# A change to a kernel

A Trainium2 kernel in Tile. Each change is traced through the code before it is run; then its result is given, and at the end why.

## The inputs

From the reference program:

~~~python
kernel_name = 'mk_seq_postln_d2_jaxref_r4_9bc4da'
~~~

The reference program's inputs, by name, type and shape:

~~~text
L0_attn_data: float32 [4, 1024, 1024]
L0_attn_weight: float32 [1024, 1024]
L0_attn_mask: int32 [1024, 1024]
L0_ffn_weight: float32 [1024, 1024]
L0_ffn_bias: float32 [1024]
L0_ffn_lora_A: float32 [3, 16, 1024]
L0_ffn_lora_B: float32 [3, 1024, 16]
L0_ffn_lora_start_indices: int32 [4]
L1_attn_Win: float32 [128, 1024]
L1_attn_bin: float32 [128]
L1_attn_ln1_w: float32 [4, 128]
L1_attn_ln1_b: float32 [4, 128]
L1_attn_phz_re: float32 [4, 128]
L1_attn_phz_im: float32 [4, 128]
L1_attn_lc_re: float32 [4, 128]
L1_attn_lc_im: float32 [4, 128]
L1_attn_sc_lin: float32 [4, 128]
L1_attn_ln2_w: float32 [4, 128]
L1_attn_ln2_b: float32 [4, 128]
L1_attn_W1: float32 [4, 512, 128]
L1_attn_b1: float32 [4, 512]
L1_attn_W2: float32 [4, 128, 512]
L1_attn_b2: float32 [4, 128]
L1_attn_lnl_w: float32 [128]
L1_attn_lnl_b: float32 [128]
L1_attn_Wout: float32 [1024, 128]
L1_attn_bout: float32 [1024]
L1_ffn_W: float32 [1024, 1024]
L1_ffn_b: float32 [1024]
L1_ffn_A: float32 [8, 16, 1024]
L1_ffn_B: float32 [8, 1024, 16]
L1_ffn_router_W: float32 [8, 1024]
L1_ffn_router_b: float32 [8]
~~~

## The kernel

This version passes the check below. Parts that the changes do not touch are left out, as marked.

~~~python
from contextlib import ExitStack
from functools import partial
import concourse.bass as bass
import concourse.tile as tile
from concourse import mybir
from concourse._compat import with_exitstack
from concourse.bass import ds
from concourse.masks import make_identity
F32 = mybir.dt.float32
I32 = mybir.dt.int32
AF = mybir.ActivationFunctionType
ALU = mybir.AluOpType
AX = mybir.AxisListType
PSUM = bass.MemoryType.PSUM
P = 128
NB = 4
S = 1024
D = 1024
NT = NB * S // P
TB = S // P
KC = D // P
HF = 512
BLK = 32
N_LORA, R0 = 3, 16
N_EXP, R1 = 8, 16
LORA_SCALE0 = 1.0
LORA_SCALE1 = 2.0
Q_START, Q_STOP = 179, S - 1
DEPTH, DIM, DFF = 4, 128, 512
FC = DFF // P
# ... lines 31 to 36 stand in the diff
COL = {n: i * DEPTH for i, n in enumerate(_NAMES)}
COL["b1"] = len(_NAMES) * DEPTH
COL["bin"] = COL["b1"] + DEPTH * FC
# ... lines 40 to 43 left out
def block_kernel(
# ... lines 45 to 64 left out
    b3_d: bass.AP,
    rw_d: bass.AP,
    rb_d: bass.AP,
# ... lines 68 to 74 stand in the diff
    small = ctx.enter_context(tc.tile_pool(name="small", bufs=2))
    sb = ctx.enter_context(tc.tile_pool(name="sb", bufs=1))
    def dram(name, shape):
        return tc.dram_tile(shape, F32, name=name)
    a1_s = dram("a1_s", [KC, P, D])
    a3_s = dram("a3_s", [KC, P, D])
    a0q_s = dram("a0q_s", [7, 2, P, 4, HU])
    a1q_s = [dram(f"a1q{b}_s", [7, 2, P, 4, HU]) for b in range(NB)]
    a3q_s = [dram(f"a3q{b}_s", [7, P, 4, HF]) for b in range(NB)]
    lo_s = [dram(f"lo{i}_s", [P, D]) for i in range(4)]
    win_s = dram("win_s", [P, KC, DIM])
    wout_s = dram("wout_s", [P, D])
    bias3_s = dram("bias3_s", [1, D])
    mw_s = [dram(f"mw{l}_s", [P, 2 * DFF]) for l in range(DEPTH)]
    ct_s = [dram(f"ct{l}_s", [P, S]) for l in range(DEPTH)]
    sn_s = [dram(f"sn{l}_s", [P, S]) for l in range(DEPTH)]
    x2_s = [[dram(f"x2_{g}_{i}_s", [P, 2, 4, HU]) for i in range(2)] for g in range(NU)]
    x3_s = [dram(f"x3_{g}_s", [P, 2, 2, 2, 4, P]) for g in range(NU)]
    blocks = const.tile([P, P], F32, name="blocks")
    G.memset(blocks, 0.0)
    for i in range(P // BLK):
        G.memset(blocks[ds(i * BLK, BLK), ds(i * BLK, BLK)], 1.0)
    ident = const.tile([P, P], F32, name="ident")
    make_identity(nc, ident)
    ones = const.tile([P, P], F32, name="ones")
    G.memset(ones, 1.0)
    cen = const.tile([P, P], F32, name="cen")
    V.tensor_scalar(cen, ident, -1.0 / DIM, None, ALU.add)
    avg_d = const.tile([P, 32], F32, name="avg_d")
    G.memset(avg_d, 1.0 / D)
    avg_c = const.tile([P, 32], F32, name="avg_c")
    G.memset(avg_c, 1.0 / DIM)
# ... lines 107 to 114 left out
    rad = const.tile([P, DEPTH], F32, name="rad")
    g1i = const.tile([P, DEPTH], F32, name="g1i")
    g2i = const.tile([P, DEPTH], F32, name="g2i")
# ... lines 118 to 120 left out
    bias1c = const.tile([P, KC], F32, name="bias1c")
    boutc = const.tile([P, KC], F32, name="boutc")
    csc = const.tile([P, DEPTH, P], F32, name="csc")
    sel = const.tile([P, NB], F32, name="sel")
    own = const.tile([P, N_EXP], F32, name="own")
    rw = const.tile([P, KC, N_EXP], F32, name="rw")
    rb = const.tile([P, N_EXP], F32, name="rb")
    def big(name, shape, tag, bufs):
        return sb.tile(shape, F32, name=name, tag=tag, bufs=bufs)
    def half_tile(name):
        return big(name, [P, U], "act", 8)
# ... lines 132 to 144 left out
    mmp = ctx.enter_context(tc.tile_pool(name="ps_mm", bufs=4, space=PSUM))
# ... lines 146 to 151 left out
        return mmp.tile([P, U], F32, name="mm", tag="mm")
    def spot(name):
        return pcp.tile([P, U], F32, name=name, tag="pc")
    def centre_rows(w, n, out=None):
        out = w if out is None else out
        rs = small.tile([P, 1], F32, name="crow", tag="crow", bufs=4)
        k = w.shape[0]
        A.activation(w, w, AF.Identity, accum_out=rs[:k])
        V.tensor_scalar(rs[:k], rs[:k], 1.0 / n, None, ALU.mult)
        V.tensor_scalar(out, w, rs[:k], None, ALU.subtract)
    def rstd_rows(sums, n, avg, tag):
        seg = n // 4
        ps = stat(tag, S // 4)
        for j in range(4):
            T.matmul(
                ps[ds(32 * j, 32), :seg], lhsT=avg, rhs=sums[:, ds(j * seg, seg)],
                start=True, stop=True, tile_position=(0, 32 * j),
            )
        sd = small.tile([P, S // 4], F32, name="sd", tag=tag, bufs=1)
        A.activation(sd[:, :seg], ps[:, :seg], AF.Sqrt, bias=eps)
        V.reciprocal(sd[:, :seg], sd[:, :seg])
        return sd, seg
    def spread(dst, sd, seg):
        for j in range(4):
            G.partition_broadcast(
                dst[:, ds(j * seg, seg)], sd[32 * j : 32 * j + 1, :seg], channels=P
            )
    mark = [None]
    def prep_lora(a_d, b_d, ka, kb, n):
        at = rank("at_raw")
# ... lines 182 to 197 left out
    startf = small.tile([P, 4], F32, name="startf", bufs=1)
    V.tensor_copy(startf, starts)
    need = small.tile([P, 1], F32, name="need", bufs=1)
    G.memset(need, 2.0)
    for row, n in ((R0, 1), (2 * R0, 2), (64, 0), (64 + R0, 1), (64 + 2 * R0, 2)):
        G.affine_select(
            out=need, in_=need, compare_op=ALU.is_ge, fill=2.0 + n,
            base=row - 1, pattern=[[0, 1]], channel_multiplier=-1,
        )
    for b in range(NB):
        le = small.tile([P, 4], F32, name="le")
        V.tensor_scalar(le, startf, float(b), None, ALU.is_le)
        cnt = small.tile([P, 1], F32, name="cnt")
        V.tensor_reduce(cnt, le, AX.X, ALU.add)
# ... lines 212 to 214 left out
    braw = small.tile([2 * KC, P], F32, name="braw", bufs=1)
    nc.sync.dma_start(braw[:KC, :], bias1_d.rearrange("o (c p) -> (o c) p", p=P))
    nc.sync.dma_start(braw[KC:, :], bout_d.rearrange("o (c p) -> (o c) p", p=P))
    btp = stat("sd", 2 * KC)
    T.transpose(btp, braw, ident[: 2 * KC, : 2 * KC])
    bcol = small.tile([P, 2 * KC], F32, name="bcol", bufs=1)
    V.tensor_copy(bcol, btp)
    def centre_cols(dst, src):
        tot = stat("sd", KC)
        T.matmul(tot, lhsT=ones, rhs=src, start=True, stop=True)
        m = small.tile([P, 1], F32, name="mcol")
        V.tensor_reduce(m, tot, AX.X, ALU.add)
        V.tensor_scalar(m, m, 1.0 / D, None, ALU.mult)
        V.tensor_scalar(dst, src, m, None, ALU.subtract)
# ... lines 229 to 246 stand in the diff
        def put_slot(k, t):
            if len(q.shape) == 5:
                dma(q[k, :, :, c, :].rearrange("o p n -> p o n"),
                    t.rearrange("p (o n) -> p o n", n=HU))
            else:
                dma(q[k, :, c, :], t)
        x, y = halves(w[:, 0, :]), halves(w[:, 1, :])
        for k, t in enumerate((x[0], x[1], y[0], y[1], s1, s2, s4)):
            put_slot(k, t)
    def x_tiles():
        return [k8("xT", [P, U // P, 4, P]) for _ in range(2)]
    xT = x_tiles()
    w0 = [None] * KC
    w0p = []
    first = [bank() for _ in range(4)] + [spot("mm") for _ in range(2)]
    def first_x(c):
        return xT[c // 4][:, :, c % 4, :]
    for n, c in enumerate((0, 4, 1, 5, 2, 6, 3, 7)):
        tag, bufs = (("blk", 5), ("h", 2), ("blk", 5), ("blk", 5))[n % 4]
        mk = sb.tile([P, D], I32, name="mk", tag=tag, bufs=bufs)
        nc.sync.dma_start(mk, mask_d[ds(c * P, P), :])
        if c < 4:
            w0p.append(k8("w0", [P, 2, D]))
        w = w0[c] = w0p[c % 4][:, c // 4, :]
        nc.sync.dma_start(w, w0_d[ds(c * P, P), :])
        nc.sync.dma_start(
            first_x(c), xT_d[ds(0, U // P), :, c, :].rearrange("t p n -> p t n")
        )
        rows = small.tile([P, D // BLK], F32, name="rows", tag="rows")
        V.tensor_reduce(rows, mk.rearrange("p (n j) -> p n j", j=BLK), AX.X, ALU.add)
        sums = stat(("sd", "sc")[n % 2], D // BLK)
        T.matmul(sums, lhsT=blocks, rhs=rows, start=True, stop=True)
        keep = small.tile([P, D // BLK, 1], F32, name="keep", tag="keep")
        V.tensor_scalar(keep.rearrange("p n j -> p (n j)"), sums, 0.0, None, ALU.is_gt)
        w3d = w.rearrange("p (n j) -> p n j", j=BLK)
        V.tensor_tensor(w3d, w3d, keep.to_broadcast([P, D // BLK, BLK]), ALU.mult)
        V.tensor_tensor(w[:, ds(c * P, P)], w[:, ds(c * P, P)], ident, ALU.add)
        centre_rows(w, D)
        for o in range(6):
            T.matmul(
# ... lines 287 to 327 stand in the diff
        clock[0] += 1
    def square_in(z, bias, ssum, start):
        s3 = ssum.rearrange("p (t n) -> p t n", n=HU)
        kw = {} if bias is None else dict(bias=bias)
        if start:
            A.activation(s3, z, AF.Square, **kw)
# ... lines 334 to 340 stand in the diff
        spread(rs, sd, seg)
        return rs
    def z_tiles():
        return [k8("z1", [P, 2, 4, HU]) for _ in range(2)]
    def t_tiles(shape):
        return [k8("tt", [P, 2] + shape) for _ in range(2)]
    def moving(z, t):
        return (z[0][0], t[0][1], t[0][0], t[1][0], z[1][1], z[1][0], t[1][1])
# ... lines 349 to 355 stand in the diff
            c21, c22 = z[1][:, 0, cs, :], z[1][:, 1, cs, :]
            for i in range(7):
                w = block("wq", [P, 4, HU])
                nc.sync.dma_start(w, q[SLOTS0[i], p])
                ps = bank().rearrange("p (o n) -> p o n", n=HU)
                for o in range(2):
                    product(ps[:, o, :], lambda c: w[:, c, ds(o * P, P)], ops[i], 4)
                if i == 0:
                    A.copy(c11, ps)
                elif i == 1:
                    V.tensor_tensor(c21, ps, c11, ALU.add)
                elif i == 2:
                    V.tensor_tensor(c12, ps, c21, ALU.add)
                elif i == 3:
                    V.tensor_tensor(c22, ps, c12, ALU.add)
                    V.tensor_tensor(c21, ps, c21, ALU.add)
                elif i == 4:
# ... lines 373 to 382 stand in the diff
        for j in range(2):
            mark[0] = nc.sync.dma_start(
                x[j],
                xT_d[ds(g * (U // P), U // P), :, ds(4 * j, 4), :].rearrange("t p c n -> p t c n"),
# ... lines 387 to 393 stand in the diff
    def mixed(z, t):
        q = [[z[j][:, h] for h in range(2)] for j in range(2)]
        return [
            (lambda a: lambda c: a[:, c, :])(a) for a in moving(q, [[k[:, 0], k[:, 1]] for k in t])
        ]
    def stage0(ops):
# ... lines 400 to 421 stand in the diff
        def after(p, j):
            r4 = norm["rs"].rearrange("p (t o n) -> p t o n", o=1, n=HU)
            r4 = r4.to_broadcast([P, 2, 2, HU])
            y = z[j][:, :, ds(2 * p, 2), :]
            V.tensor_tensor(y, y, r4, ALU.mult)
            for c in range(2 * p, 2 * p + 2):
                k = 4 * j + c
# ... lines 429 to 438 stand in the diff
            win = c4("win")
            nc.sync.dma_start(win, win_s.rearrange("p c n -> p (c n)"))
            ps = bank()
            product(
                ps.rearrange("p (t n) -> p t n", n=HU),
# ... lines 444 to 458 stand in the diff
                if o % 4 == 0:
                    st["y"] = pair("x3")
                y = st["y"][:, o % 4 // 2, ds(o % 2 * U, U)]
# ... lines 462 to 467 stand in the diff
            )
            V.tensor_tensor(y, ps, y, ALU.add)
# ... lines 470 to 484 stand in the diff
                        z[c][:, ds(i * HU, HU)].rearrange("p (m n) -> p m n", n=P),
                    )
                junk = big("sq", [P, U], "sq", 2)
                A.activation(
# ... lines 489 to 504 stand in the diff
        V.tensor_reduce(mx, e, AX.X, ALU.max)
        V.tensor_scalar(e, e, mx, None, ALU.subtract)
        A.activation(e, e, AF.Exp)
        tot = small.tile([P, 1], F32, name="tot", tag="tot")
        V.tensor_reduce(tot, e, AX.X, ALU.add)
        V.reciprocal(tot, tot)
        V.tensor_tensor(e, e, own, ALU.mult)
        mine = small.tile([P, 1], F32, name="mine", tag="mine")
        V.tensor_reduce(mine, e, AX.X, ALU.add)
# ... lines 514 to 520 stand in the diff
        else:
            x = [block("x3", [P, 2, 4, P]) for _ in range(2)]
# ... lines 523 to 532 stand in the diff
        (c11, c12), (c21, c22) = (halves(z[:, m, :]) for m in range(2))
        bl, br = halves(bias3)
        st = small.tile([P, 2, 2], F32, name="st4", tag="st4", bufs=4)
        def squares(m, n):
            sq = big("sq", [P, U], "sq", 2)
            A.activation(
                sq, z[:, m, ds(n * HF, HF)], AF.Square, accum_out=st[:, m, n : n + 1]
            )
        for k in range(7):
            ps = product(bank(), lambda c: ops[k][:, c, :], lambda c: wq[k][:, c, :], 4)
# ... lines 543 to 545 left out
            elif k == 1:
                V.tensor_tensor(c12, ps, c12, ALU.add)
                V.tensor_tensor(c21, ps, c11, ALU.add)
            elif k == 2:
                V.tensor_tensor(c12, ps, c12, ALU.add)
            elif k == 3:
# ... lines 552 to 554 left out
            elif k == 4:
                V.tensor_tensor(c12, ps, c12, ALU.add)
                squares(0, 1)
            elif k == 5:
                V.tensor_tensor(c11, ps, c11, ALU.add)
                squares(0, 0)
# ... lines 561 to 574 stand in the diff
        def start():
            st["a"], st["b"] = aT, b = rank("aT"), rank("b")
            for k in sorted(set(at)):
                nc.sync.dma_start(aT[ds(k, n), :], lo_s[ka][:n, :])
                nc.sync.dma_start(b[ds(k, n), :], lo_s[kb][:n, :])
                V.tensor_scalar(b[ds(k, n), :], b[ds(k, n), :], gate(k), None, ALU.mult)
        def add(c, i, js):
            if c not in st:
                st[c] = w_of(c)
            for j in js:
                k = at[j]
                ps = product(
                    bank(), lambda _: st["a"][ds(k, n), ds((4 * i + c) * P, P)],
                    lambda _: st["b"][ds(k, n), ds(j * HF, HF)], 1,
                )
# ... lines 590 to 600 stand in the diff
            partial(add, c, i, (j,)) for c in range(4) for i in range(2) for j in range(2)
        ]
    def reload(src, c):
        w = pair("w")
# ... lines 605 to 646 stand in the diff
                j, f = divmod(n, FC)
# ... lines 648 to 654 stand in the diff
                    hj = hs[b][:, ds(j * HF, HF)]
                    V.scalar_tensor_tensor(hj, st["o"], b2c[:, l : l + 1], hj, ALU.add, ALU.add)
            for n in items[FC * step : FC * step + FC]:
                j, f = divmod(n, FC)
                a = spot("a_ps")
                T.matmul(
# ... lines 661 to 682 stand in the diff
            w_of or partial(reload, a1_s), 0, 1, NR0, lambda k: sel[ds(k, NR0), b : b + 1],
# ... lines 684 to 713 stand in the diff
    def evict0(o, ps):
        z = z1[o // 4][:, :, o % 4, :]
        A.copy(z, ps.rearrange("p (t n) -> p t n", n=HU))
# ... lines 717 to 722 stand in the diff
            k, wi = 4 * i + c, w[:, i, :]
            mark[0] = nc.sync.dma_start(wi, src[ds(k * P, P), :])
            V.tensor_tensor(wi[:, ds(k * P, P)], wi[:, ds(k * P, P)], ident, ALU.add)
            centre_rows(wi, D)
            G.dma_start(dst[k], wi)
# ... lines 728 to 732 left out
    start, pieces = adapt1(0, lambda c: w1p[c], A.dma_start)
    start()
    for o in (6, 7):
        ps = bank()
        product(
# ... lines 738 to 748 stand in the diff
    nc.sync.dma_start(win3, win_d)
    wr = small.tile([P, KC, 1], F32, name="wr", bufs=1)
    V.tensor_reduce(wr.rearrange("p c o -> p (c o)"), win3, AX.X, ALU.add)
    V.tensor_scalar(wr, wr, 1.0 / DIM, None, ALU.mult)
    V.tensor_tensor(win3, win3, wr.to_broadcast([P, KC, DIM]), ALU.subtract)
    G.dma_start(win_s, win3)
    for dst, src, n in ((binc, cols("bin", 1), 1), (b2c, cols("b2"), DEPTH)):
        cp = stat("sd", DEPTH)
        T.matmul(cp[:, :n], lhsT=cen, rhs=src, start=True, stop=True)
        V.tensor_copy(dst, cp[:, :n])
    def operands0(c):
# ... lines 760 to 766 stand in the diff
    def enter(g, ops, rs):
        stage1(g, ops, rs, a1q_s[g // 2])
    def mw_prep(l):
        def load():
            V.tensor_scalar(csc[:, l, :], cen, col("sc_lin", l), None, ALU.mult)
            st["mw"] = mw = c4("mw_raw")
            nc.sync.dma_start(mw[:, :DFF], mw1_d[l])
            nc.sync.dma_start(mw[:, DFF:].rearrange("p (f n) -> p f n", n=DIM), mw2_d[l])
        def work():
            mw = st["mw"]
            bp = stat("sd", FC)
            for f in range(FC):
                T.matmul(
                    bp[:, f : f + 1], lhsT=mw[:, ds(f * P, P)], rhs=col("ln2_b", l),
# ... lines 781 to 785 left out
            V.tensor_scalar(mw[:, :DFF], mw[:, :DFF], col("ln2_w", l), None, ALU.mult)
            m2 = mw[:, DFF:].rearrange("p (f n) -> p f n", n=DIM)
            mr = small.tile([P, FC, 1], F32, name="mr")
            V.tensor_reduce(mr.rearrange("p f o -> p (f o)"), m2, AX.X, ALU.add)
            V.tensor_scalar(mr, mr, 1.0 / DIM, None, ALU.mult)
            V.tensor_tensor(m2, m2, mr.to_broadcast([P, FC, DIM]), ALU.subtract)
            G.dma_start(mw_s[l], mw)
        st = {}
        return load, work
    def wout_prep():
        def load():
            st["wo"] = wo = c4("wout_raw")
            nc.sync.dma_start(wo, wout_d)
        def work():
            wo = st["wo"]
            op = stat("sd", KC)
            for c in range(KC):
                T.matmul(
# ... lines 804 to 806 left out
            V.tensor_tensor(bcol[:, KC:], bcol[:, KC:], op, ALU.add)
            centre_cols(boutc, bcol[:, KC:])
            V.tensor_scalar(wo, wo, col("lnl_w"), None, ALU.mult)
            centre_rows(wo, D)
            G.dma_start(wout_s, wo)
# ... lines 812 to 817 stand in the diff
        def new(tag, bufs=None):
            return small.tile([P, DEPTH], F32, name=tag, tag=tag, bufs=bufs)
        re, im = cols("phz_re"), cols("phz_im")
        m, t0, t1 = new("m", 1), new("t0"), new("t1")
# ... lines 822 to 824 left out
        V.tensor_scalar(t1, im, -1.0, None, ALU.mult)
        V.tensor_tensor(m, m, t1, ALU.max)
# ... lines 827 to 841 left out
        A.activation(nrm, q, AF.Sqrt)
# ... lines 843 to 858 left out
        for k in range(1, NLV):
            c0, s0, c1, s1 = pc[:, k - 1, :], ps[:, k - 1, :], pc[:, k, :], ps[:, k, :]
# ... lines 861 to 875 left out
        for l in range(DEPTH):
            ct, sn = big("ct", [P, S], "ct", 1), big("sn", [P, S], "sn", 1)
            V.memset(ct[:, 0:1], 1.0)
            V.memset(sn[:, 0:1], 0.0)
            for k in range(NLV):
                n = 1 << k
                ck, sk = pc[:, k, l : l + 1], ps[:, k, l : l + 1]
                lo, hi = ds(0, n), ds(n, n)
                w1t = big("w1t", [P, S], "t", 2)
                V.tensor_scalar(w1t[:, :n], sn[:, lo], sk, None, ALU.mult)
                V.scalar_tensor_tensor(
                    ct[:, hi], ct[:, lo], ck, w1t[:, :n], ALU.mult, ALU.subtract
                )
                w2t = big("w2t", [P, S], "t", 2)
                V.tensor_scalar(w2t[:, :n], ct[:, lo], sk, None, ALU.mult)
                V.scalar_tensor_tensor(
                    sn[:, hi], sn[:, lo], ck, w2t[:, :n], ALU.mult, ALU.add
                )
            G.dma_start(ct_s[l], ct)
            G.dma_start(sn_s[l], sn)
        G.memset(own, 1.0)
        G.affine_select(
            out=own, in_=own, compare_op=ALU.is_ge, fill=0.0,
            base=0, pattern=[[-R1, N_EXP]], channel_multiplier=1,
        )
        G.affine_select(
            out=own, in_=own, compare_op=ALU.is_ge, fill=0.0,
            base=R1 - 1, pattern=[[R1, N_EXP]], channel_multiplier=-1,
        )
        nc.sync.dma_start(rw, rw_d)
        nc.sync.dma_start(rb, rb_d.partition_broadcast(P))
    def last_prep():
        prep_lora(a3_d, b3_d, 2, 3, NR1)
# ... lines 909 to 911 left out
        G.dma_start(bias3_s, b3r)
    for n, (load, work) in enumerate([mw_prep(l) for l in range(DEPTH)] + [wout_prep()]):
        put(35 + 5 * n, load)
        put(39 + 5 * n, work)
    put(33, tables)
# ... lines 917 to 922 stand in the diff
    nxt = load_x(2)
    enter(1, ops, rs)
    for g in range(2, NU):
        ops, rs = stage0(nxt)
        if g + 1 < NU:
            nxt = load_x(g + 1)
        enter(g, ops, rs)
    bias3 = c4("bias3")
    nc.sync.dma_start(bias3, bias3_s.partition_broadcast(P))
    def load_w3(b):
        wq = []
        for k in range(7):
            w = k8("w3q", [P, 4, HF])
            nc.sync.dma_start(w, a3q_s[b][SLOTS1[k]])
            wq.append(w)
        return wq
    pairs = [(g, i) for g in range(NU) for i in range(2)]
    ops = load_x3(0, 0)
    for n, (g, i) in enumerate(pairs):
        if n % 4 == 0:
# ... lines 943 to 951 stand in the diff
    def chunked(w):
        return w.reshape(w.shape[0], KC, P).transpose(2, 1, 0)
    x = g["L0_attn_data"].reshape(NB * S, D)
    p = {k[len("L1_attn_"):]: v for k, v in g.items() if k.startswith("L1_attn_")}
    par = [p[n].T for n in _NAMES]
    par.append(p["b1"].reshape(DEPTH * FC, P).T)
    par += [p[n].reshape(DIM, 1) for n in ("bin", "lnl_w", "lnl_b")]
    arrays = {
        "x": x,
        "xT": x.reshape(NT, P, KC, P).transpose(0, 3, 2, 1),
        "w0": g["L0_attn_weight"].T,
        "mask": g["L0_attn_mask"].T,
        "w1": g["L0_ffn_weight"].T,
# ... lines 965 to 971 left out
        "mw2": p["W2"].reshape(DEPTH, DIM, FC, P).transpose(0, 3, 2, 1),
        "wout": p["Wout"].T,
        "bout": p["bout"].reshape(1, D),
        "w3": g["L1_ffn_W"].T,
        "bias3": g["L1_ffn_b"].reshape(1, D),
        "a3": chunked(g["L1_ffn_A"].reshape(N_EXP * R1, D)),
        "b3": g["L1_ffn_B"].transpose(0, 2, 1).reshape(N_EXP * R1, D),
        "rw": chunked(g["L1_ffn_router_W"]),
        "rb": g["L1_ffn_router_b"].reshape(1, N_EXP),
    }
    return {f"in_{k}_dram": np.ascontiguousarray(v) for k, v in arrays.items()}
def kernel(**inputs):
# ... lines 984 to 987 left out
    args = [
        nc.dram_tensor(n, a.shape, mybir.dt.from_np(a.dtype), kind="ExternalInput").ap()
        for n, a in arrays.items()
    ]
    args.append(nc.dram_tensor("out_0_dram", (NB * S, D), F32, kind="ExternalOutput").ap())
# ... lines 993 to 996 left out
~~~

## The check

Each version is built for the chip and then run in the instruction-level simulator with its race detector on. The run must end, and the outputs must be finite and agree with the reference within bounds. A version can fail by a data race, a semaphore race, a deadlock, NaN or inf, wrong values, a read of memory that it has not written, or a refusal by the build. The simulator fills memory that was never written with NaN and refuses most reads of bytes that still belong to an earlier tile. Tile gives a tile its slot at its first write; tiles of one tag take their slots in the order in which the code first writes them, while other ready work may be reordered; a deadlock over slots is found when the kernel is built. The race detector takes semaphore waits and drains, with what follows from them, as order. Queue order serves between TensorE's matmuls and transposes, except in the row-tile case below; on another engine it does not order a compute instruction's write after an earlier compute instruction's read, whatever the distance. It also counts as data races, when nothing orders them, two engines on one PSUM bank and 32-partition quadrant, reads included; two matmuls from different row tiles of one tiling mode into one bank and quadrant; and two Pool instructions in which different Q7 cores both read or both write the same 16 partitions, the cores being counted from each operand's start partition. A wait on an engine's compute instruction covers its earlier compute instructions. Most reads of SBUF or PSUM bytes last written under another tensor's name are refused, padding included.

## Change 1, to the kernel above

~~~diff
--- before.py
+++ after.py
@@ -31,6 +31,7 @@
 EPS = 1e-5
 U = 512
 NU = NB * S // U
+PRODUCT = 3.7
 HU = U // 2
 LAYER = 13
 _NAMES = ["ln1_w", "ln1_b", "phz_re", "phz_im", "lc_re", "lc_im", "sc_lin", "ln2_w", "ln2_b", "b2"]
@@ -68,7 +69,30 @@
     out_d: bass.AP,
 ):
     nc = tc.nc
-    V, A, G, T = nc.vector, nc.scalar, nc.gpsimd, nc.tensor
+    A, G = nc.scalar, nc.gpsimd
+    ordered = [False]
+    class InOrder:
+        def __init__(self, engine):
+            self.engine, self.last = engine, None
+        def follow(self, ins):
+            if self.last is not None:
+                tc.add_manual_dep(
+                    ins.ins, self.last.ins.name,
+                    mybir.DependencyInfo(
+                        mybir.DependencyClass.NoSync, mybir.DependencyReason.DATA
+                    ),
+                    reason="order",
+                )
+            self.last = ins
+        def __getattr__(self, name):
+            op = getattr(self.engine, name)
+            def call(*args, **kw):
+                ins = op(*args, **kw)
+                if ordered[0]:
+                    self.follow(ins)
+                return ins
+            return call
+    V, T = InOrder(nc.vector), InOrder(nc.tensor)
     NR0 = N_LORA * R0
     NR1 = N_EXP * R1
     const = ctx.enter_context(tc.tile_pool(name="const", bufs=1))
@@ -229,18 +253,32 @@
     centre_cols(bias1c, bcol[:, :KC])
     SLOTS0 = (0, 5, 4, 1, 6, 2, 3)
     SLOTS1 = (0, 5, 4, 1, 3, 2, 6)
-    def left_sums(lo, hi, out, e):
+    def left_sum(k, lo, hi, out):
         s1, s2, s3, s4 = out
-        e.tensor_tensor(s1, lo[1], hi[1], ALU.add)
-        e.tensor_tensor(s2, s1, lo[0], ALU.subtract)
-        e.tensor_tensor(s3, lo[0], lo[1], ALU.subtract)
-        e.tensor_tensor(s4, hi[0], s2, ALU.subtract)
-    def right_sums(lo, hi, out, e):
+        if k == 1:
+            V.tensor_tensor(s1, lo[1], hi[1], ALU.add)
+        elif k == 2:
+            V.tensor_tensor(s2, s1, lo[0], ALU.subtract)
+        elif k == 3:
+            V.tensor_tensor(s3, lo[0], lo[1], ALU.subtract)
+        else:
+            V.tensor_tensor(s4, hi[0], s2, ALU.subtract)
+    def left_sums(lo, hi, out):
+        for k in range(1, 5):
+            left_sum(k, lo, hi, out)
+    def right_sum(k, lo, hi, out):
         t1, t2, t3, t4 = out
-        e.tensor_tensor(t1, lo[1], lo[0], ALU.subtract)
-        e.tensor_tensor(t2, hi[1], t1, ALU.subtract)
-        e.tensor_tensor(t3, hi[1], lo[1], ALU.subtract)
-        e.tensor_tensor(t4, hi[0], t2, ALU.subtract)
+        if k == 1:
+            V.tensor_tensor(t1, lo[1], lo[0], ALU.subtract)
+        elif k == 2:
+            V.tensor_tensor(t2, hi[1], t1, ALU.subtract)
+        elif k == 3:
+            V.tensor_tensor(t3, hi[1], lo[1], ALU.subtract)
+        else:
+            V.tensor_tensor(t4, hi[0], t2, ALU.subtract)
+    def right_sums(lo, hi, out):
+        for k in range(1, 5):
+            right_sum(k, lo, hi, out)
     def halves(w):
         return [w[:, ds(j * HF, HF)] for j in range(2)]
     def store_operands(q, c, w, s1, s2, s4, dma):
@@ -287,41 +325,40 @@
                 first[o].rearrange("p (t n) -> p t n", n=P), lhsT=w[:, ds(o * P, P)],
                 rhs=first_x(c), start=(n == 0), stop=(n == KC - 1),
             )
-    last_pe = [None]
-    def in_turn(ins):
-        if last_pe[0] is not None:
-            tc.add_manual_dep(
-                ins.ins, last_pe[0].ins.name,
-                mybir.DependencyInfo(
-                    mybir.DependencyClass.NoSync, mybir.DependencyReason.DATA
-                ),
-                reason="dense order",
-            )
-        last_pe[0] = ins
     def product(ps, lhs, rhs, n):
         for c in range(n):
             ins = T.matmul(ps, lhsT=lhs(c), rhs=rhs(c), start=(c == 0), stop=(c == n - 1))
-            if c == 0:
-                in_turn(ins)
+            if c == 0 and not ordered[0]:
+                T.follow(ins)
         return ps
     plan = {}
-    taken = {}
     clock = [12]
-    def put(at, *pieces):
-        plan.setdefault(at, []).extend(pieces)
-    def put_in(lo, hi, pieces):
-        n, most = len(pieces), 0
-        while True:
-            free = [k for k in range(lo, hi + 1) for _ in range(most + 1 - taken.get(k, 0))]
-            if len(free) >= n:
-                break
-            most += 1
+    time_pe, time_dve = {}, {}
+    def count(at, pe, dve):
+        time_pe[at] = time_pe.get(at, PRODUCT) + pe
+        time_dve[at] = time_dve.get(at, 0.0) + dve
+    def put(at, piece, pe=0.0, dve=0.0):
+        plan.setdefault(at, []).append(piece)
+        count(at, pe, dve)
+    def put_in(lo, hi, pieces, pe, dve):
+        room = [
+            max(time_pe.get(k, PRODUCT) - time_dve.get(k, 0.0), 0.0) + 0.2
+            for k in range(lo, hi + 1)
+        ]
+        total, done, k, at = sum(room), 0.0, lo, []
         for i, piece in enumerate(pieces):
-            k = free[i * len(free) // n]
-            taken[k] = taken.get(k, 0) + 1
-            put(k, piece)
+            while k < hi and done + room[k - lo] < total * (i + 0.5) / len(pieces):
+                done += room[k - lo]
+                k += 1
+            at.append(k)
+            put(k, piece, pe, dve)
+        return at
     def later(n, piece):
         put(clock[0] + n, piece)
+    adds = []
+    def add_squares():
+        while adds:
+            adds.pop(0)()
     def tick():
         for piece in plan.pop(clock[0], ()):
             piece()
@@ -334,7 +371,7 @@
         else:
             sq = big("sq", [P, U], "sq", 2)
             A.activation(sq.rearrange("p (t n) -> p t n", n=HU), z, AF.Square, **kw)
-            V.tensor_tensor(ssum, ssum, sq, ALU.add)
+            adds.append(lambda: V.tensor_tensor(ssum, ssum, sq, ALU.add))
     def norm_rows(ssum):
         rs = big("rs", [P, U], "rs", 2)
         sd, seg = rstd_rows(ssum, U, avg_d, "sd")
@@ -349,7 +386,7 @@
     def t_out(t, cs=None):
         o = [t[0][:, 0], t[0][:, 1], t[1][:, 0], t[1][:, 1]]
         return o if cs is None else [a[:, cs, :] for a in o]
-    def project(q, ops, z, after):
+    def project(q, ops, z, after, early=None):
         for p in range(2):
             cs = ds(2 * p, 2)
             c11, c12 = z[0][:, 0, cs, :], z[0][:, 1, cs, :]
@@ -373,10 +410,13 @@
                     V.tensor_tensor(c12, ps, c12, ALU.add)
                 elif i == 5:
                     V.tensor_tensor(c11, ps, c11, ALU.add)
-                    after(p, 0)
                 else:
                     V.tensor_tensor(c21, ps, c21, ALU.add)
-                    after(p, 1)
+                if early:
+                    early(p, i)
+                add_squares()
+                if i > 4:
+                    after(p, i - 5)
                 tick()
     def load_x(g):
         x = x_tiles()
@@ -387,7 +427,8 @@
             )
         quarter = [[x[j][:, ds(2 * h, 2)] for h in range(2)] for j in range(2)]
         t = t_tiles([2, 4, P])
-        right_sums(quarter[0], quarter[1], t_out(t), G)
+        for k, at in zip((1, 2, 3, 4), (4, 6, 8, 10)):
+            later(at, partial(right_sum, k, quarter[0], quarter[1], t_out(t)))
         return [
             (lambda a: lambda c: a[:, :, c, :])(a) for a in moving(quarter, [[k[:, 0], k[:, 1]] for k in t])
         ]
@@ -400,22 +441,29 @@
         ssum, z, t = big("ssum", [P, U], "ssum", 2), z_tiles(), t_tiles([4, HU])
         norm = {}
         def after(p, j):
-            cs = ds(2 * p, 2)
             for c in range(2 * p, 2 * p + 2):
                 square_in(z[j][:, :, c, :], None, ssum, p == 0 and j == 0 and c == 0)
-            if j:
-                right_sums(
-                    [z[0][:, h, cs, :] for h in range(2)], [z[1][:, h, cs, :] for h in range(2)],
-                    t_out(t, cs), (G, V)[p],
-                )
-        project(a0q_s, ops, z, after)
+        def early(p, i):
+            cs = ds(2 * p, 2)
+            lo, hi = ([z[j][:, h, cs, :] for h in range(2)] for j in range(2))
+            for k in {4: (3,), 5: (1, 2), 6: (4,)}.get(i, ()):
+                right_sum(k, lo, hi, t_out(t, cs))
+        project(a0q_s, ops, z, after, early)
         later(1, lambda: norm.update(rs=norm_rows(ssum)))
         return mixed(z, t), norm
-    def finish_ln(z, ssum, bias):
-        rs = norm_rows(ssum)
-        for c in range(KC):
-            r = rs if len(z[c].shape) == 2 else rs.rearrange("p (t n) -> p t n", n=HU)
-            V.scalar_tensor_tensor(z[c], z[c], bias[:, c : c + 1], r, ALU.add, ALU.mult)
+    def finish_ln(at, z, ssum, bias, then):
+        st = {}
+        def rows():
+            st["rs"] = norm_rows(ssum)
+        def half(j):
+            for c in range(4 * j, 4 * j + 4):
+                rs = st["rs"]
+                r = rs if len(z[c].shape) == 2 else rs.rearrange("p (t n) -> p t n", n=HU)
+                V.scalar_tensor_tensor(z[c], z[c], bias[:, c : c + 1], r, ALU.add, ALU.mult)
+            then(j)
+        later(at, rows)
+        later(at + 1, partial(half, 0))
+        later(at + 2, partial(half, 1))
     def stage1(g, ops, norm, q):
         ssum = big("ssum", [P, U], "ssum", 2)
         z = [whole("z2", [P, 2, 4, HU]) for _ in range(2)]
@@ -429,10 +477,8 @@
                 square_in(z[j][:, :, c, :], bias1c[:, k : k + 1], ssum, k == 0)
         project(q, ops, z, after)
         chunks = [z[c // 4][:, :, c % 4, :] for c in range(KC)]
-        def finish():
-            finish_ln(chunks, ssum, bias1c)
-            for j in range(2):
-                nc.sync.dma_start(x2_s[g][j], z[j])
+        def finished(j):
+            nc.sync.dma_start(x2_s[g][j], z[j])
         def into():
             if g % 2 == 0:
                 hs[g // 2] = big("h", [P, S], "h", 2)
@@ -444,15 +490,14 @@
                 lambda c: win[:, ds(c * DIM, DIM)], lambda c: chunks[c], KC,
             )
             A.activation(hs[g // 2][:, ds((g % 2) * U, U)], ps, AF.Identity, bias=binc)
-        later(1, finish)
+        finish_ln(1, chunks, ssum, bias1c, finished)
         later(7, into)
     def leave(g):
-        st, z = {}, []
-        def piece(o):
+        st, z = {}, {}
+        def load(o):
             if o == 0:
                 st["w"] = c4("wout")
                 nc.sync.dma_start(st["w"], wout_s)
-                st["sum"] = big("ssum", [P, U], "ssum", 2)
             if g % 2 == 0:
                 y = half_tile("x3")
             else:
@@ -462,6 +507,11 @@
             nc.sync.dma_start(
                 y.rearrange("p (t n) -> p t n", n=HU), x2_s[g][o // 4][:, :, o % 4, :]
             )
+            z[o] = y
+        def piece(o):
+            if o == 0:
+                st["sum"] = big("ssum", [P, U], "ssum", 2)
+            y = z[o]
             ps = product(
                 bank(), lambda _: st["w"][:, ds(o * P, P)],
                 lambda _: hs[g // 2][:, ds((g % 2) * U, U)], 1,
@@ -470,15 +520,13 @@
             square_in(
                 y.rearrange("p (t n) -> p t n", n=HU), boutc[:, o : o + 1], st["sum"], o == 0
             )
-            z.append(y)
             if o == KC - 1:
-                later(2, done)
-        def done():
-            finish_ln(z, st["sum"], boutc)
-            if g % 2 == 0:
+                finish_ln(2, z, st["sum"], boutc, done)
+        def done(j):
+            if g % 2 == 0 and j == 0:
                 qs[g // 2] = small.tile([P, 2, KC], F32, name="qs", tag="qs")
             lo, hi = ((Q_START, U), (0, Q_STOP - U))[g % 2]
-            for c in range(KC):
+            for c in range(4 * j, 4 * j + 4):
                 for i in range(2):
                     nc.sync.dma_start(
                         x3_s[g][:, i, c // 4, :, c % 4, :],
@@ -489,16 +537,20 @@
                     junk[:, lo:hi], z[c][:, lo:hi], AF.Identity,
                     accum_out=qs[g // 2][:, g % 2, c : c + 1],
                 )
-        return [partial(piece, o) for o in range(KC)]
+        return [partial(load, o) for o in range(KC)], [partial(piece, o) for o in range(KC)]
     def route(qs):
-        q = small.tile([P, KC], F32, name="q", tag="q")
-        V.tensor_tensor(q, qs[:, 0, :], qs[:, 1, :], ALU.add)
-        V.tensor_scalar(q, q, 1.0 / (Q_STOP - Q_START), None, ALU.mult)
+        q = small.tile([P, KC, 1], F32, name="q", tag="q")
+        q2 = q.rearrange("p c o -> p (c o)")
+        V.tensor_tensor(q2, qs[:, 0, :], qs[:, 1, :], ALU.add)
+        V.tensor_scalar(q2, q2, 1.0 / (Q_STOP - Q_START), None, ALU.mult)
+        qr = small.tile([P, KC, N_EXP], F32, name="qr", tag="qr")
+        V.tensor_tensor(qr, rw, q.to_broadcast([P, KC, N_EXP]), ALU.mult)
+        qe = small.tile([P, N_EXP], F32, name="qe", tag="qe")
+        V.tensor_reduce(qe, qr.rearrange("p c e -> p e c"), AX.X, ALU.add)
+        return qe
+    def weights(qe):
         lg = stat("sd", N_EXP)
-        for c in range(KC):
-            qr = small.tile([P, P], F32, name="qr", tag="qr")
-            V.tensor_scalar(qr, ones, q[:, c : c + 1], None, ALU.mult)
-            T.matmul(lg, lhsT=qr, rhs=rw[:, c, :], start=(c == 0), stop=(c == KC - 1))
+        T.matmul(lg, lhsT=ones, rhs=qe, start=True, stop=True)
         e = small.tile([P, N_EXP], F32, name="e", tag="e")
         V.tensor_tensor(e, lg, rb, ALU.add)
         mx = small.tile([P, 1], F32, name="mx", tag="mx")
@@ -514,7 +566,7 @@
         g = small.tile([P, 1], F32, name="gate", tag="gate")
         V.tensor_scalar(g, mine, tot, LORA_SCALE1, ALU.mult, ALU.mult)
         return g
-    def load_x3(g, i):
+    def load_x3(g, i, at=None):
         if i:
             x = k8("x3", [P, 2, 2, 4, P])
             x = [x[:, j] for j in range(2)]
@@ -523,10 +575,13 @@
         for j in range(2):
             nc.sync.dma_start(x[j], x3_s[g][:, i, j])
         s12, s4 = (block("s", [P, 2, 4, P]) for _ in range(2))
-        left_sums(
-            [x[0][:, m] for m in range(2)], [x[1][:, m] for m in range(2)],
-            (s12[:, 0], s12[:, 1], x[0][:, 1], s4[:, 0]), G,
-        )
+        lo, hi = ([x[j][:, m] for m in range(2)] for j in range(2))
+        out = (s12[:, 0], s12[:, 1], x[0][:, 1], s4[:, 0])
+        if at is None:
+            left_sums(lo, hi, out)
+        else:
+            for k in range(1, 5):
+                later(at + (k > 2), partial(left_sum, k, lo, hi, out))
         return (x[0][:, 0], s12[:, 1], s12[:, 0], x[0][:, 1], s4[:, 0], x[1][:, 0], x[1][:, 1])
     def stage3(g, i, ops, wq, bias3):
         z = whole("z4", [P, 2, D]) if g or i else pair("z4")
@@ -561,14 +616,17 @@
             else:
                 V.tensor_tensor(c21, ps, c21, ALU.add)
                 squares(1, 0)
+            add_squares()
             tick()
-        for m in range(2):
+        def finish(m):
             r = small.tile([P, 1], F32, name="r4", tag="r4", bufs=4)
             V.tensor_scalar(st[:, m, 1:2], st[:, m, 1:2], 1.0 / D, EPS, ALU.mult, ALU.add)
             A.activation(r, st[:, m, 0:1], AF.Sqrt, bias=st[:, m, 1:2], scale=1.0 / D)
             V.reciprocal(r, r)
             V.tensor_scalar(z[:, m, :], z[:, m, :], r, None, ALU.mult)
             nc.sync.dma_start(out_d[ds(g * U + (2 * i + m) * P, P), :], z[:, m, :])
+        for m in range(2):
+            later(m, partial(finish, m))
     def merge(w_of, ka, kb, n, gate, sums, q, dma):
         st = {}
         at = (0, 64) if n <= 64 else (0, 0)
@@ -590,11 +648,16 @@
                 w = st[c][:, i, ds(j * HF, HF)]
                 V.tensor_tensor(w, w, ps, ALU.add)
             if i and 1 in js:
-                w = st[c]
-                s1, s2, s4 = (half_tile("s") for _ in range(3))
-                x = halves(w[:, 0, :])
-                sums(x, halves(w[:, 1, :]), (s1, s2, x[1], s4), V)
-                store_operands(q, c, w, s1, s2, s4, dma)
+                if c == 3 or not ordered[0]:
+                    operands(c)
+                else:
+                    put(clock[0] + 1, partial(operands, c))
+        def operands(c):
+            w = st[c]
+            out = [half_tile("s") for _ in range(3)]
+            x = halves(w[:, 0, :])
+            sums(x, halves(w[:, 1, :]), (out[0], out[1], x[1], out[2]))
+            store_operands(q, c, w, *out, dma)
         if n <= 64:
             return start, [partial(add, c, i, (0, 1)) for c in range(4) for i in range(2)]
         return start, [
@@ -605,42 +668,50 @@
         for i in range(2):
             nc.sync.dma_start(w[:, i, :], src[4 * i + c])
         return w
-    def channel_rs(h):
-        sq = big("csq", [P, S], "t", 2)
-        A.activation(sq, h, AF.Square)
-        sd, seg = rstd_rows(sq, S, avg_c, "sc")
-        rs = big("crs", [P, S], "t", 2)
-        spread(rs, sd, seg)
-        return rs
     def sequence(b, at):
         st = {}
-        def first(l):
+        def square():
+            st["sq"] = sq = big("csq", [P, S], "t", 2)
+            A.activation(sq, hs[b], AF.Square)
+        def rows():
+            sd, seg = rstd_rows(st["sq"], S, avg_c, "sc")
+            st["rs"] = rs = big("crs", [P, S], "t", 2)
+            spread(rs, sd, seg)
+        def tables_in(l):
             st["ct"], st["sn"] = ct, sn = big("ct", [P, S], "ct", 1), big("sn", [P, S], "sn", 1)
             nc.sync.dma_start(ct, ct_s[l])
             nc.sync.dma_start(sn, sn_s[l])
+        def weights_in(l):
             st["mw"] = big("mw", [P, 2 * DFF], "mw", 1)
             nc.sync.dma_start(st["mw"], mw_s[l])
-            y = channel_rs(hs[b])
+        def normed():
+            st["y"] = y = st["rs"]
             V.tensor_tensor(y, hs[b], y, ALU.mult)
+        def first(l):
+            normed()
+            y = st["y"]
             A.activation(y, y, AF.Silu, bias=col("ln1_b", l), scale=col("ln1_w", l))
-            st["u"] = u = big("u", [P, S], "t", 2)
-            decay = rad[:, l : l + 1].to_broadcast([P, S])
-            V.tensor_tensor(u, ct, y, ALU.mult)
-            V.tensor_tensor_scan(u, decay, u, g1i[:, l : l + 1], ALU.mult, ALU.add)
-            V.tensor_tensor(y, sn, y, ALU.mult)
-            V.tensor_tensor_scan(y, decay, y, g2i[:, l : l + 1], ALU.mult, ALU.add)
-            V.tensor_tensor(u, ct, u, ALU.mult)
-            V.tensor_tensor(y, sn, y, ALU.mult)
+        def scan(l, k):
+            y = st["y"]
+            turn, out = ((st["ct"], big("u", [P, S], "t", 2)), (st["sn"], y))[k]
+            V.tensor_tensor(out, turn, y, ALU.mult)
+            V.tensor_tensor_scan(
+                out, rad[:, l : l + 1].to_broadcast([P, S]), out,
+                (g1i, g2i)[k][:, l : l + 1], ALU.mult, ALU.add,
+            )
+            st[k] = out
+        def joined():
+            u, y = st[0], st[1]
+            V.tensor_tensor(u, st["ct"], u, ALU.mult)
+            V.tensor_tensor(y, st["sn"], y, ALU.mult)
             V.tensor_tensor(u, u, y, ALU.add)
         def convolved(l):
             for j in range(2):
                 js = ds(j * HF, HF)
                 cv = spot("cv")
-                T.matmul(cv, lhsT=csc[:, l, :], rhs=st["u"][:, js], start=True, stop=True)
+                T.matmul(cv, lhsT=csc[:, l, :], rhs=st[0][:, js], start=True, stop=True)
                 V.tensor_tensor(hs[b][:, js], hs[b][:, js], cv, ALU.add)
-        def second(l):
-            st["y"] = y = channel_rs(hs[b])
-            V.tensor_tensor(y, hs[b], y, ALU.mult)
+            square()
         def forward(l, step):
             mw, items = st["mw"], list(range(2 * FC))
             for n in items[FC * step - FC : FC * step]:
@@ -648,7 +719,7 @@
                 if f == 0:
                     st["o"] = accp.tile([P, HF], F32, name="o2", tag="o2")
                 T.matmul(
-                    st["o"], lhsT=mw[:, ds(DFF + f * DIM, DIM)], rhs=st[n],
+                    st["o"], lhsT=mw[:, ds(DFF + f * DIM, DIM)], rhs=st[n, "a"],
                     start=(f == 0), stop=(f == FC - 1),
                 )
                 if f == FC - 1:
@@ -661,22 +732,31 @@
                     a, lhsT=mw[:, ds(f * P, P)], rhs=st["y"][:, ds(j * HF, HF)],
                     start=True, stop=True,
                 )
-                st[n] = s = big("a_sb", [P, HF], "a_sb", 4)
+                st[n, "a"] = s = big("a_sb", [P, HF], "a_sb", 4)
                 A.activation(s, a, AF.Silu, bias=b1c[:, l * FC + f : l * FC + f + 1])
-        def final():
-            y = channel_rs(hs[b])
-            V.tensor_tensor(hs[b], hs[b], y, ALU.mult)
-        layer = LAYER - (b == NB - 1)
+            if step == 2:
+                square()
+        gap = b < NB - 1
+        layer = LAYER - 1 + gap
+        put(at - 1, square)
         for l in range(DEPTH):
             base = at + layer * l
-            put(base, partial(first, l))
-            put(base + 6, partial(convolved, l))
-            put(base + 7, partial(second, l))
-            for step in range(3):
-                put(base + layer - 3 + step, partial(forward, l, step))
-            for k in (6, layer - 3, layer - 2, layer - 1):
-                taken[base + k] = taken.get(base + k, 0) + 1
-        put(at + layer * DEPTH, final)
+            put(base - 3, partial(tables_in, l))
+            put(base, rows, 0.9 + 0.9, 1.6)
+            put(base, partial(weights_in, l))
+            put(base + 1, partial(first, l), 0.0, 1.2)
+            put(base + 2 + gap, partial(scan, l, 0), 0.0, 3.6)
+            put(base + 3 + gap, partial(scan, l, 1), 0.0, 3.6)
+            put(base + 4 + gap, joined, 0.0, 3.6)
+            put(base + 6 + gap, partial(convolved, l), 1.8, 1.4)
+            put(base + 7 + gap, rows, 0.9 + 0.9, 1.6)
+            put(base + 8 + gap, normed, 0.0, 1.2)
+            for step, (pe, dve) in enumerate(((3.5, 0.0), (7.0, 0.75), (3.5, 0.75))):
+                put(base + 9 + gap + step, partial(forward, l, step), pe, dve)
+        def final():
+            V.tensor_tensor(hs[b], hs[b], st["rs"], ALU.mult)
+        put(at + layer * DEPTH, rows, 0.9 + 0.9, 1.6)
+        put(at + layer * DEPTH + 1, final, 0.0, 1.2)
     hs, qs = {}, {}
     def adapt1(b, w_of=None, dma=nc.sync.dma_start):
         return merge(
@@ -684,30 +764,52 @@
             left_sums, a1q_s[b], dma,
         )
     def adapt3(b, lo, hi):
-        gate = {}
+        st = {}
+        def logits():
+            st["qe"] = route(qs[b])
         def weigh():
-            gate[0] = route(qs[b])
+            st["gate"] = weights(st["qe"])
         start, pieces = merge(
-            partial(reload, a3_s), 2, 3, NR1, lambda k: gate[0],
+            partial(reload, a3_s), 2, 3, NR1, lambda k: st["gate"],
             right_sums, a3q_s[b], nc.sync.dma_start,
         )
-        put(lo, weigh)
-        put(lo + 1, start)
-        put_in(lo + 3, hi, pieces)
+        put(lo, logits, 0.0, 0.8)
+        put(lo + 1, weigh, 0.1, 2.0)
+        put(lo + 2, start, 0.0, 0.8)
+        put_in(lo + 4, hi, pieces, 0.9, 1.4)
+    for k in range(28 * NU):
+        g, n = divmod(k, 28)
+        stage, i = n // 14, n % 7
+        count(k, 0.0, (0.0, 0.7, 0.7, 1.4, 0.7, 0.7, 2.1)[i] + 1.4 * (i == 0))
+        if stage:
+            count(k, 0.0, 1.2 * (i > 4))
+        else:
+            count(k, 0.0, (0.0, 0.0, 0.0, 0.0, 0.7, 1.4, 0.7)[i])
+        if n in (15, 29):
+            count(k, 0.9, 0.9)
+        if n in (16, 17, 30, 31):
+            count(k, 0.0, 2.8 * (n > 20))
+        if n in (18, 20, 22, 24):
+            count(k, 0.0, 1.2)
+        if n == 21:
+            count(k, 6.9, 0.0)
+    for k in range(28 * NU, 42 * NU):
+        i = (k - 28 * NU) % 7
+        count(k, 0.0, (2.3, 2.3, 2.1, 2.8, 0.7, 0.7, 0.7)[i])
     for b in range(NB):
         sequence(b, 56 * (b + 1) + 9)
-    for g in range(NU):
-        at = 28 * g + 35
-        taken[at] = taken.get(at, 0) + 1
     for b in range(NB):
         if b:
             start, pieces = adapt1(b)
-            put(56 * b - 5, start)
-            put_in(56 * b - 3, 56 * b + 8, pieces)
+            put(56 * b - 5, start, 0.0, 1.5)
+            put_in(56 * b - 3, 56 * b + 8, pieces, 1.8, 2.8)
         lo, hi, gate = (
-            56 * b + 120 + 2 * (b == 2), 56 * b + 138, 56 * b + 144
+            56 * b + 121 + 2 * (b == 2), 56 * b + 138, 56 * b + 144
         ) if b < NB - 1 else (283, 292, 297)
-        put_in(lo, hi, leave(2 * b) + leave(2 * b + 1))
+        two = [leave(2 * b + k) for k in range(2)]
+        at = put_in(lo, hi, two[0][1] + two[1][1], 0.9, 1.4)
+        for k, load in zip(at, two[0][0] + two[1][0]):
+            put(k - 2, load)
         adapt3(b, gate, gate + (17, 8)[b == NB - 1])
     ssum0 = big("ssum", [P, U], "ssum", 2)
     z1, t1 = z_tiles(), t_tiles([4, HU])
@@ -717,6 +819,7 @@
         square_in(z, None, ssum0, o == 0)
     for o in range(6):
         evict0(o, first[o])
+        add_squares()
     def prep_weight(dst, src, c, tile_of):
         w = tile_of("w")
         for i in range(2):
@@ -738,11 +841,12 @@
             ps.rearrange("p (t n) -> p t n", n=P), lambda c: w0[c][:, ds(o * P, P)], first_x, KC
         )
         evict0(o, ps)
+        add_squares()
         for piece in pieces[4 * (o - 6) : 4 * (o - 5)]:
             piece()
         clock[0] += 1
     quarter = [[z1[j][:, h] for h in range(2)] for j in range(2)]
-    right_sums(quarter[0], quarter[1], t_out(t1), V)
+    right_sums(quarter[0], quarter[1], t_out(t1))
     norm1 = dict(rs=norm_rows(ssum0))
     win = c4("win_raw")
     win3 = win.rearrange("p (c n) -> p c n", n=DIM)
@@ -760,7 +864,7 @@
         w = w0p[c]
         x = halves(w[:, 0, :])
         s1, s2, s4 = (half_tile("s") for _ in range(3))
-        left_sums(x, halves(w[:, 1, :]), (s1, s2, x[1], s4), G)
+        left_sums(x, halves(w[:, 1, :]), (s1, s2, x[1], s4))
         store_operands(a0q_s, c, w, s1, s2, s4, A.dma_start)
     for c in range(4):
         put(15 + 2 * c, partial(operands0, c))
@@ -812,6 +916,7 @@
         st = {}
         return load, work
     def tables():
+        V = nc.vector
         NLV = 10
         pc = small.tile([P, NLV, DEPTH], F32, name="pc", bufs=1)
         ps = small.tile([P, NLV, DEPTH], F32, name="ps", bufs=1)
@@ -917,6 +1022,7 @@
     put(68, last_prep)
     for c in range(4):
         put(72 + 5 * c, partial(prep_weight, a3_s, w3_d, c, pair))
+    ordered[0] = True
     nxt = load_x(1)
     enter(0, mixed(z1, t1), norm1)
     ops, rs = stage0(nxt)
@@ -943,9 +1049,10 @@
             wq = load_w3(g // 2)
         now = ops
         if n + 1 < len(pairs):
-            ops = load_x3(*pairs[n + 1])
+            ops = load_x3(*pairs[n + 1], 2)
         stage3(g, i, now, wq, bias3)
-    assert not plan
+    while plan:
+        tick()
 def _layout(inputs):
     import numpy as np
     g = {k: np.asarray(v) for k, v in inputs.items()}
~~~

### Trace

1. Hunks in order.
- `PRODUCT` is a scheduling number. `InOrder` wraps V and T.
- `left_sum`/`right_sum` split the sums into four pieces, always on V.
- `product` follows T only while `ordered[0]` is false; `put_in` weighs its slots.
- `adds` defers the square additions (tags `sq`, `ssum`).
- `project` gains `early`. `load_x` spreads its sums over +4, +6, +8, +10 (tag of `k8`).
- `finish_ln` runs in three ticks. `leave` splits load from piece (`act`, `pair`).
- `route` is split; its logits come from one matmul with `ones`.
- `load_x3` delays its sums (`blk`). The `stage3` finish is delayed. `merge` delays `operands`.
- `sequence` is split (`t`, `ct`, `sn`, `mw`).
- `adapt3`, the counts and the offsets are new. `tables` uses plain `nc.vector`. `ordered[0] = True` stands before `load_x(1)`. The tail drains `plan`.

2. What does `InOrder` do? Once `ordered[0]` is set, every V instruction outside `tables` and every T instruction has a NoSync edge to the one before it. Such a V instruction that waits for a slot therefore holds back all such V work written later. Any slot that only later V work can free becomes a cycle. ACT and Pool stay free. This is the question to put to each tag.

3. Are the values of `early` right? At i=3, c22 is final; at i=4, c12; at i=5, c11; at i=6, c21. Sum 3 (i=4) is c22 - c12. Sums 1 and 2 (i=5) are c12 - c11 and c22 - t1. Sum 4 (i=6) is c21 - t2. Each reads final data, so the arithmetic matches the removed call.

4. Are the deferred adds complete before `norm_rows`? The last squares of a stage are queued at i=6 of p=1. The next product calls `add_squares()` before its own `tick()`, and `rows` comes at +1 or +2. The additions precede the matmuls that read `ssum`.

5. Is there a cycle on `ssum`, bufs 2? For b=0, `put_in(121, 138, ...)` has room totalling about 47.3, and one piece takes about 2.96. The even batch of `leave` lands at 121, 122, 124, 127, 128, 129, 131, 131. The odd one lands at 132, 132, 133 four times, 134, 136. Stage 1 of g=4 first writes its `ssum` at 131, in the slot freed at 127. The odd sum, at 132, needs the even one, which is read by `rows` at 133. The odd add is emitted in the product of 133 and blocks V there. T must still reach `rows`: the four pieces of 133 fill four `mm` banks, and the product's own bank is emptied by `A.copy`. The `rows` matmuls write a `stat` tile, so T gets there. Tight, but no cycle. b=1 repeats it; for b=2 and 3 no stage holds a sum.

6. Sequence, tag `t`, bufs 2: csq is read by the `rows` matmuls before `u` is written; crs is done at `joined` before the next csq; `u` is done at `convolved` before the next crs. `ct` and `sn` are last read at base+5 (+4 for b=3), and the next `tables_in` is at base+10 (+9 for b=3). `final` comes at 118, 174, 230, 282; the `leave` windows start at 121, 177, 235, 283.

7. Router and tail: b=3 finishes `leave` by 296 and `logits` is at 297. The adapt pieces end at 305, any delayed operand by 306, and `load_w3(3)` comes at 308. `load_x3(6, 0)` is at 301. DRAM writes precede their reads. The new matmul sums `qe` over 128 partitions through `ones`, as the eight old ones did.

8. `blk`, bufs 5 by the `mk` line: with i=0 current, four are held (x0, x1, s12, s4) and the next s12 takes the fifth. The next s4 is written in the tick of product 3; the current s12 was last read by product 2. That wait points backwards, so it closes.

9. Now the `k8` tag in the start-up. Who holds tiles at clock 14, when `nxt = load_x(1)` is traced? `w0p` has four tiles (`k8("w0", [P, 2, D])`), `z1` two and `t1` two: eight. `z1` and `t1` are operands of `enter(0, mixed(z1, t1), norm1)`, whose products run over clocks 14 to 27. The first `xT` pair is finished once o=7 has run.

10. When do the `w0p` tiles go free? `put(15 + 2 * c, partial(operands0, c))` reads them at 15, 17, 19 and 21, with sums on V instead of G, then stores. The tiles of `load_x(1)` are first written as x0, x1 (DMA), then t[0] by `later(4, right_sum 1)` at 18, then t[1] by sum 3 at 22. x0 and x1 take the slots of `w0p[0]` and `w0p[1]`, freed after 15 and 17. The tile t[0] is the third new one and needs a ninth slot or a freed one, such as the slot of `w0p[2]`. That one is read by `left_sums` at 19, which is later V work.

11. How many slots does `k8` have? Its definition is among the left-out lines, so it is not settled by print. The printed use fits eight exactly. During `stage0` there are x, t, z, t in twos: 8. During `enter` plus `load_x` there are z, t, x, t: 8. `stage3` has seven `w3q` plus one `x3`: 8. Each tile is 2048 floats, 8 KiB. The other printed tags (`act` 16, `blk` 20, `h` 8, `ct`/`sn` 8, `t` 8, `mw` 4, `a_sb` 8, `ssum`/`rs`/`sq` 12 KiB) already make 84 KiB beside 64. `whole`, `pair`, `rank`, `c4` and the constants come on top, against about 208 KiB usable by the Trainium skill's SBUF page. A spare ninth is unlikely.

12. Follow the case with eight. V reaches `V.tensor_tensor(t1, lo[1], lo[0], ALU.subtract)` of clock 18 and waits for a slot. The remaining holders are z1 and t1, between them needed by T products up to clock 27, `w0p[2]` and `w0p[3]`, needed by V at 19 and 21, and x0 and x1, needed by this sum and the next. T cannot run on to clock 27, since V must empty the banks of the products after 18 and there are four. Nothing frees a slot, as it seems. Before the change these sums were Pool work and V had no forced order, so `operands0(2)` could go ahead.

13. In steady state the same tag is harmless: `load_x(2)` comes after `stage0` has finished its four inputs, and t[0] at +4 finds two free slots. The danger is only in the first round, where `w0p` still occupies slots.

14. Weighing: values, DRAM order, `ssum`, `blk` and `t` close. The finding is the slot cycle at clock 18 between t[0] of `load_x(1)` and `w0p[2]`. It would not be found at all if `k8` has nine slots. The exact fit at eight makes the cycle the likelier case. The forecast is a deadlock over slots, found at the build.

Verdict before the run: it deadlocks (chance of passing: 35 in 100).

### Result

The version deadlocked.

~~~text
DeadlockException: Deadlock detected!
Tile w_9106 (needed by I-9107, InstDMACopy from kernel.py::669) is waiting for a slot of tag 'pair' of pool 'sb' (bufs=2); all of that tag's slots are held by w_9051, w_9079.
Tile mm_9164 (needed by I-9165, InstMatmult from kernel.py::90) is waiting for a slot of tag 'mm' (without tag= or offset=, a tile's tag is its name) of pool 'ps_mm' (bufs=4); all of that tag's slots are held by mm_9109, mm_9128, mm_9137, mm_9156.
If the tiles on a line above must be live at the same time, raise bufs= for their tag or give some of them another tag.
  line 1100, in kernel: with tile.TileContext(nc) as tc:
~~~

## Trying a fix

The message's first line concerns `pair`, bufs 2: `w_9106` is a tile of `reload`, and `w_9051` and `w_9079` hold both slots. The `mm` line follows from V standing still.

For b=3, `put_in(301, 305)` sees rooms 1.6, 1.6, 1.8, 1.1, 3.2. The sixteen `adapt3` pieces fall 3, 3, 3, 1, 6. The last piece of c=0 runs at 302; the new `put(clock[0] + 1, partial(operands, c))` appends its operands to the end of 303. The ninth piece, c=2's first, stands earlier in 303. Its add on V waits for `w_9106`, which needs the slot that only `operands(0)`, later on V, can free.

The repair must trace `operands(c - 2)` before tile c is taken. Doing so in `add` covers every `merge` and keeps the delay elsewhere.

~~~diff
--- before.py
+++ after.py
@@ -639,4 +639,6 @@
         def add(c, i, js):
             if c not in st:
+                if c > 1:
+                    operands(c - 2)
                 st[c] = w_of(c)
             for j in js:
@@ -654,4 +656,7 @@
                     put(clock[0] + 1, partial(operands, c))
         def operands(c):
+            if ("stored", c) in st:
+                return
+            st["stored", c] = True
             w = st[c]
             out = [half_tile("s") for _ in range(3)]
~~~

The sums and stores of c=0 now precede the load for c=2, so the slot wait points backwards. The queued second call returns at once. Tile c=3, at 305, needs `operands(1)`, traced at 304. `operands(2)` still runs at 306, before `load_w3(3)` at 308. Three `act` tiles are wanted slightly earlier; `leave` should have freed them. The remaining risk is a fault hidden behind this one, at the tail or in the simulator. Passing is likely. Chance of passing: 80 in 100.

The patched version passed the check.

The run confirms that the patch cures the fault for the check: the build ends and the outputs agree with the reference. The patched version was not run on a chip. In the b=3 window `operands(0)` moves ahead of the ninth piece within tick 303; the delay otherwise stays. "The repair must trace `operands(c - 2)`" is too strong: a third `pair` slot, if space allows, would also break this cycle.

## Why change 1 failed

The rule is that an engine held to written order may not wait, directly or through other engines, for a slot whose release needs its own later instructions. It comes from the slot rule in the check, taken with the V order that step 2 describes. Before the change `add` ran the sums and stores at once with the last piece of a tile, ahead of any later `w_of(c)`, and V had no forced order.

On a chip. The build stops while the instructions are being ordered, so no program exists and nothing reaches a chip.

The trace in hindsight. The deadlock was forecast from a wrong cause. Step 2 named the right mechanism, forced V order against slots, but no step counted `pair`. Step 7 noted "any delayed operand by 306" and did not compare the places of `operands(0)` and the load for c=2 inside one tick.

Step 11, "A spare ninth is unlikely", rested on a left-out line. The patched version keeps the `load_x` schedule and the `k8` first writes and passes, so a ninth slot, or equal relief, is likely.

Step 12, "Nothing frees a slot", passed over `z1[0]`: its last reader is T's product of clock 21, which T can reach within the four banks while V waits, and its slot then serves t[0]. The build went past clock 18 to the b=3 window and named no `k8` tile, so that cycle was not there. In step 14, "The finding is the slot cycle at clock 18" should name the `pair` cycle of the b=3 window instead.

To carry over. When the work that frees a pooled tile is deferred by appending it to a later tick and an engine that does part of it is held to written order, run the placement for every window, the shortest above all. Check that this engine's part is written before the engine's first instruction that waits, directly or through others, for the tile that reuses the slot.
